# Per-expert PSUM banks for the slot-to-token lookup and the expert down-projection

A Trainium2 kernel in raw Bass, reviewed for correctness before it was run.

## The reference

~~~python
import numpy as np
import jax
import jax.numpy as jnp
def _softmax(x, axis=-1):
    return jax.nn.softmax(x, axis=axis)
def _gelu(x):
    return jax.nn.gelu(x, approximate=True)
def _silu(x):
    return jax.nn.silu(x)
def _sigmoid(x):
    return jax.nn.sigmoid(x)
def _layernorm(x, axis=-1, eps=1e-05):
    m = jnp.mean(x, axis=axis, keepdims=True)
    v = jnp.var(x, axis=axis, keepdims=True)
    return (x - m) / jnp.sqrt(v + eps)
def _scatter_add(tgt, idx, src, axis=0):
    return tgt.at[idx].add(src)
def _segment_sum(src, seg, n):
    return jax.ops.segment_sum(src, seg, n)
kernel_name = 'mk_metaformer_d1_conv_nchw512_r4_369be5'
def setup_inputs(seed: int=0):
    np.random.seed(seed)
    _w = jnp.asarray
    def _rec_inputs():
        import jax
        import jax.numpy as jnp
        _gk = jax.random.key(seed)
        x = -0.000125 + 0.9999 * jax.random.normal(jax.random.fold_in(_gk, 1), (16, 128, 16, 16), jnp.float32)
        return x
    x = _rec_inputs()
    def _L0_conv_setup():
        import jax, jax.numpy as jnp
        import numpy as np
        EPS = 1e-08
        def _compute_W(V, C, eps=EPS):
            W = jnp.eye(C, dtype=V.dtype)
            def step(W, v):
                v = v / (jnp.linalg.norm(v) + eps)
                W = W - 2.0 * jnp.outer(v, v @ W)
                return (W, None)
            W, _ = jax.lax.scan(step, W, V)
            return W
        key = jax.random.key(seed)
        k1, k2 = jax.random.split(key)
        x = jax.random.normal(k1, (16, 128, 16, 16), dtype=jnp.float32)
        V = jax.random.normal(k2, (32, 128), dtype=jnp.float32)
        return {'x': x, 'V': V}
    _L0_conv_all = _L0_conv_setup()
    _L0_conv_in = {k: v for k, v in _L0_conv_all.items() if k in ('V',)}
    del _L0_conv_all
    def _L0_ffn_setup():
        import jax, jax.numpy as jnp
        import numpy as np
        NUM_EXPERTS = 32
        GROUP_SIZE = 4
        NUM_GROUPS = NUM_EXPERTS // GROUP_SIZE
        C_CAP = 1.0
        key = jax.random.key(seed)
        ks = jax.random.split(key, 5)
        B, S, H = (16, 512, 128)
        D_FF = int(H * 4 * (2.0 / 3.0))
        x = jax.random.normal(ks[0], (B, S, H), dtype=jnp.float32)
        W_router = jax.random.normal(ks[1], (H, NUM_EXPERTS), dtype=jnp.float32) * (1.0 / np.sqrt(H))
        b_router = jnp.zeros((NUM_EXPERTS,), dtype=jnp.float32)
        W_up = jax.random.normal(ks[2], (NUM_GROUPS, H, D_FF), dtype=jnp.float32) * (1.0 / np.sqrt(H))
        b_up = jnp.zeros((NUM_GROUPS, D_FF), dtype=jnp.float32)
        W_down = jax.random.normal(ks[3], (NUM_EXPERTS, D_FF, H), dtype=jnp.float32) * (1.0 / np.sqrt(D_FF))
        b_down = jnp.zeros((NUM_EXPERTS, H), dtype=jnp.float32)
        return {'x': x, 'W_router': W_router, 'b_router': b_router, 'W_up': W_up, 'b_up': b_up, 'W_down': W_down, 'b_down': b_down}
    _L0_ffn_all = _L0_ffn_setup()
    _L0_ffn_in = {k: v for k, v in _L0_ffn_all.items() if k in ('W_router', 'b_router', 'W_up', 'b_up', 'W_down', 'b_down')}
    del _L0_ffn_all
    return {'x': x, 'L0_conv_V': _L0_conv_in['V'], 'L0_ffn_W_router': _L0_ffn_in['W_router'], 'L0_ffn_b_router': _L0_ffn_in['b_router'], 'L0_ffn_W_up': _L0_ffn_in['W_up'], 'L0_ffn_b_up': _L0_ffn_in['b_up'], 'L0_ffn_W_down': _L0_ffn_in['W_down'], 'L0_ffn_b_down': _L0_ffn_in['b_down']}
def reference(x, L0_conv_V, L0_ffn_W_router, L0_ffn_b_router, L0_ffn_W_up, L0_ffn_b_up, L0_ffn_W_down, L0_ffn_b_down):
    import jax
    import jax.numpy as jnp
    def _L0_conv_ref(x, V):
        import jax, jax.numpy as jnp
        import numpy as np
        EPS = 1e-08
        def _compute_W(V, C, eps=EPS):
            W = jnp.eye(C, dtype=V.dtype)
            def step(W, v):
                v = v / (jnp.linalg.norm(v) + eps)
                W = W - 2.0 * jnp.outer(v, v @ W)
                return (W, None)
            W, _ = jax.lax.scan(step, W, V)
            return W
        B, C, H, Wd = x.shape
        W = _compute_W(V, C)
        return jnp.einsum('oc,bchw->bohw', W, x)
    def _L0_ffn_ref(x, W_router, b_router, W_up, b_up, W_down, b_down):
        import jax, jax.numpy as jnp
        import numpy as np
        NUM_EXPERTS = 32
        GROUP_SIZE = 4
        NUM_GROUPS = NUM_EXPERTS // GROUP_SIZE
        C_CAP = 1.0
        B, S, H = x.shape
        bs = B * S
        E = NUM_EXPERTS
        k = min(int(bs * C_CAP) // E, bs)
        xf = x.reshape(bs, H)
        h = xf @ W_router + b_router
        Sm = jax.nn.softmax(h, axis=-1)
        G_ek, idx_ek = jax.lax.top_k(Sm.T, k)
        tokens = xf[idx_ek]
        D_FF = W_up.shape[-1]
        tok_g = tokens.reshape(NUM_GROUPS, GROUP_SIZE, k, H)
        up = jnp.einsum('gjkh,ghf->gjkf', tok_g, W_up) + b_up[:, None, None, :]
        act = jax.nn.silu(up).reshape(E, k, D_FF)
        Eout = jnp.einsum('ekf,efh->ekh', act, W_down) + b_down[:, None, :]
        weighted = G_ek[..., None] * Eout
        y = jnp.zeros((bs, H), dtype=x.dtype).at[idx_ek.reshape(-1)].add(weighted.reshape(-1, H))
        return y.reshape(B, S, H)
    def _gn(v, G=32, eps=1e-05):
        B_, C_, H_, W_ = v.shape
        g = v.reshape(B_, G, C_ // G, H_, W_)
        m = jnp.mean(g, axis=(2, 3, 4), keepdims=True)
        s = jnp.var(g, axis=(2, 3, 4), keepdims=True)
        return ((g - m) / jnp.sqrt(s + eps)).reshape(v.shape)
    def _ln_c(v, eps=1e-06):
        m = jnp.mean(v, axis=1, keepdims=True)
        s = jnp.var(v, axis=1, keepdims=True)
        return (v - m) / jnp.sqrt(s + eps)
    def _ln_t(v, eps=1e-05):
        m = jnp.mean(v, axis=-1, keepdims=True)
        s = jnp.var(v, axis=-1, keepdims=True)
        return (v - m) / jnp.sqrt(s + eps)
    def _to_tokens(v):
        B_, C_, H_, W_ = v.shape
        return v.reshape(B_, C_, H_ * W_).transpose(0, 2, 1)
    def _from_tokens(t, like):
        B_, C_, H_, W_ = like.shape
        return t.transpose(0, 2, 1).reshape(B_, C_, H_, W_)
    x = x + _L0_conv_ref(_ln_c(x), L0_conv_V)
    t = _to_tokens(x)
    t = t + _L0_ffn_ref(_ln_t(t), L0_ffn_W_router, L0_ffn_b_router, L0_ffn_W_up, L0_ffn_b_up, L0_ffn_W_down, L0_ffn_b_down)
    x = _from_tokens(t, x)
    return x
_drawn_inputs = setup_inputs
def setup_inputs(seed=0):
    import zlib
    import numpy as np
    out = dict(_drawn_inputs(seed))
    spreads = {'L0_ffn_b_router': (0.0, 0.8), 'L0_ffn_b_up': (0.0, 0.8), 'L0_ffn_b_down': (0.0, 0.765)}
    factors = {}
    for name, (base, spread) in spreads.items():
        noise = np.random.default_rng([zlib.crc32(name.encode()), seed]).standard_normal(out[name].shape)
        drawn = base * np.exp(spread * noise) if base else spread * noise
        out[name] = jnp.asarray(drawn.astype(out[name].dtype))
    for name, factor in factors.items():
        out[name] = (out[name] * factor).astype(out[name].dtype)
    return out
~~~

## The kernel before

This version failed with a data race:

~~~text
PsumBankConflict: PSUM bank conflict (core 0): DVE READ(PZ) and the earlier PE WRITE(PZ) both use PSUM bank 0, partitions 0-31, and nothing orders them: the earlier instruction is PE instruction #152 and engine DVE is only synchronized with PE instructions through #151. Two engines may not access one 2048-byte PSUM bank within the same 32-partition quadrant at the same time, reads included and whether or not their bytes overlap (here partitions 0-127 on PE and 0-127 on DVE): the bank is one single-ported RAM per partition and the hardware does not arbitrate. On trn2 the NEFF runs to completion and NRT reports TRAINIUM_NC_ERROR_TYPE_PSUM_COLLISION (NRT_EXEC_COMPLETED_WITH_ERR, code 1004), a colliding read can return corrupted data and a colliding Activation or DVE write is mostly dropped; measured for every pairing of a PE write, an Activation read or write and a DVE read or write in one block, clean across quadrants and across banks. Order the two with a semaphore wait, or put them on different banks. (neuron-cc's scheduler fences such pairs, in a pass concourse does not run; Tile serializes the accesses to each PSUM bank.)
Prior Instruction I-1614 :  PE Matmult wait:S[onehot_ready]>=2 out=[dt.float32@PZ_set+256:[[2048, 128], [1, 129]]] in=[dt.bfloat16@cum_set+130:[[1040, 32], [1, 129]], dt.bfloat16@onehot_set+128:[[1024, 32], [1, 128]]] start_tensor_calc=True stop_tensor_calc=True tile_size=(32, 128) tile_position=(0, 0) 
[cut]
~~~

~~~python
import numpy as np
from contextlib import ExitStack
import concourse.bass as bass
from concourse import mybir
IMAGES, C, SIDE = 16, 128, 16
PIX = SIDE * SIDE
TOK = IMAGES * PIX
E = 32
K = TOK // E
GROUPS = 8
PER = E // GROUPS
DFF = 341
HH = 32
P = 128
CH = TOK // 512
TPC = 4
TILES = TOK // P
ROW = C + E
FF = [(0, 128), (128, 128), (256, DFF - 256)]
FR = DFF - 256
LEVELS = 5
FLOOR = 2.0 ** -102
EXP_ROUNDS = 7
MAN_ROUNDS = 23
C32 = {}
_at = 0
for _n, _w in [("ident", P), ("centre", P), ("two_eye", HH), ("merge", LEVELS * HH), ("tile_start", 1), ("slot_col", 1)]:
    C32[_n] = (_at, _at + _w)
    _at += _w
C32_COLS = _at
C16 = {}
_at = 0
for _n, _w in [("ident", P), ("tri", P), ("slots", P), ("keep", CH * P)]:
    C16[_n] = (_at, _at + _w)
    _at += _w
C16_COLS = _at
CH16 = {"same_expert": (0, P), "earlier_u": (P, 2 * P), "earlier_tile": (2 * P, 3 * P)}
CH16_COLS = 3 * P
def constants():
    from ml_dtypes import bfloat16
    i = np.arange(P)
    a = np.zeros((P, C32_COLS), np.float32)
    a[:, slice(*C32["ident"])] = np.eye(P)
    a[:, slice(*C32["centre"])] = np.eye(P) - 1.0 / P
    a[:HH, slice(*C32["two_eye"])] = 2 * np.eye(HH)
    r = np.arange(HH)
    for l in range(LEVELS):
        m = (r[:, None] >> (l + 1) == r[None, :] >> (l + 1)) & ((r[:, None] >> l & 1) == 0) & ((r[None, :] >> l & 1) == 1)
        a[:HH, C32["merge"][0] + l * HH:C32["merge"][0] + (l + 1) * HH] = m.T
    a[:, C32["tile_start"][0]] = (i % TILES) * P
    a[:, C32["slot_col"][0]] = i
    b = np.zeros((P, C16_COLS), np.float32)
    b[:, slice(*C16["ident"])] = np.eye(P)
    b[:, slice(*C16["tri"])] = i[:, None] <= i[None, :]
    b[:, slice(*C16["slots"])] = i[None, :]
    b[:, slice(*C16["keep"])] = (np.arange(CH * P) % P != 0)[None, :]
    h = np.zeros((P, CH16_COLS), np.float16)
    u, e = i // E, i % E
    h[:, 0:P] = e[:, None] == e[None, :]
    h[:, P:2 * P] = (e[:, None] == e[None, :]) & (u[:, None] < u[None, :])
    q, t = i // TILES, i % TILES
    h[:, 2 * P:] = (q[:, None] == q[None, :]) & (t[:, None] < t[None, :])
    return a, b.astype(bfloat16), h
def metaformer_block(nc, x, V, w_router, b_router, w_up, b_up, w_down, b_down, c32, c16, ch16, out):
    f32, bf16, f16, i32 = mybir.dt.float32, mybir.dt.bfloat16, mybir.dt.float16, mybir.dt.int32
    ALU, ACT, AX = mybir.AluOpType, mybir.ActivationFunctionType, mybir.AxisListType
    rows = nc.dram_tensor("token_rows", (TOK, ROW), f32, kind="Internal").ap()
    acc = [nc.dram_tensor(f"acc{i}", (TOK, C), f32, kind="Internal").ap() for i in range(2)]
    ctx = ExitStack()
    with ctx:
        def sb(name, shape, dt=f32):
            return ctx.enter_context(nc.sbuf_tensor(name, shape, dt))
        def pb(name, shape, dt=f32):
            return ctx.enter_context(nc.psum_tensor(name, shape, dt))
        def sem(name):
            return ctx.enter_context(nc.semaphore(name))
        k32 = sb("k32", [P, C32_COLS])
        k16 = sb("k16", [P, C16_COLS], bf16)
        kh16 = sb("kh16", [P, CH16_COLS], f16)
        def c_(name, n=P):
            return k32[0:n, slice(*C32[name])]
        ident, centre = c_("ident"), c_("centre")
        ident16 = k16[:, slice(*C16["ident"])]
        tri16 = k16[:, slice(*C16["tri"])]
        slots16 = k16[:, slice(*C16["slots"])]
        keep16 = k16[:, slice(*C16["keep"])]
        same_expert = kh16[:, 0:P]
        earlier_u = kh16[:, P:2 * P]
        earlier_tile = kh16[:, 2 * P:3 * P]
        X = sb("X", [P, CH, 512])
        v_raw = sb("v_raw", [HH, C])
        v_n = sb("v_n", [HH, C])
        v_sq = sb("v_sq", [HH, C])
        v_norm = sb("v_norm", [HH, 2])
        v_t = sb("v_t", [P, HH])
        gm = sb("gm", [HH, LEVELS, HH])
        Tm = sb("Tm", [HH, HH])
        Tt = sb("Tt", [HH, HH])
        Am = sb("Am", [HH, HH])
        b1 = sb("b1", [HH, C])
        b2 = sb("b2", [HH, C])
        wT = sb("wT", [P, P])
        wM = sb("wM", [P, P])
        router = sb("router", [P, E])
        router_b = sb("router_b", [P, E])
        wb = sb("wb", [P, E])
        stage_w = sb("stage_w", [P, C + 2 * E])
        bn1 = sb("bn1", [P, 2, TPC, 6])
        mv1 = sb("mv1", [P, 2, TPC, 2])
        rs1 = sb("rs1", [P, CH, TPC])
        ve1 = sb("ve1", [P, 2, TPC])
        bn2 = sb("bn2", [P, 2, TPC, 6])
        mv2 = sb("mv2", [P, 2, TPC, 2])
        rs2 = sb("rs2", [P, CH, TPC])
        nb2 = sb("nb2", [P, CH, TPC])
        ve2 = sb("ve2", [P, 2, TPC])
        mhalf = sb("mhalf", [P, TPC])
        xT = sb("xT", [P, 2, TPC, C])
        x1 = sb("x1", [P, TILES, C])
        xf = sb("xf", [P, TILES, C])
        lg = sb("lg", [P, 2, TPC, E])
        mx = sb("mx", [P, 2, TPC])
        pr = sb("pr", [P, 2, TPC, E])
        sm = sb("sm", [P, 2, TPC])
        rsm = sb("rsm", [P, 2, TPC])
        S = sb("S", [P, TILES, E])
        key = sb("key", [P, CH, P])
        junk = sb("junk", [P, CH * P], bf16)
        cand = sb("cand", [P, 1])
        step = sb("step", [P, 1])
        hit = sb("hit", [P, 1])
        cnt = sb("cnt", [P, 1], f16)
        gt = sb("gt", [P, CH * P], bf16)
        eq = sb("eq", [P, CH * P], bf16)
        rank = sb("rank", [P, CH, P], bf16)
        tie_tot = sb("tie_tot", [P, CH], f16)
        tie_inc = sb("tie_inc", [P, CH], f16)
        tie_exc = sb("tie_exc", [P, CH], f16)
        one8 = sb("one8", [P, CH])
        lim = sb("lim", [P, CH])
        tie_ok = sb("tie_ok", [P, CH, P], bf16)
        sel = sb("sel", [P, CH * P], bf16)
        selT = sb("selT", [P, E, TILES], bf16)
        tot = sb("tot", [P, GROUPS], f16)
        base = sb("base", [P, GROUPS])
        bend = sb("bend", [P, GROUPS])
        cum = sb("cum", [P, GROUPS, P + 2], bf16)
        after = sb("after", [P, GROUPS, P], bf16)
        onehot = sb("onehot", [P, GROUPS, P], bf16)
        junk2 = sb("junk2", [P, P], bf16)
        below = sb("below", [P, E])
        idx = sb("idx", [P, E], i32)
        wup = sb("wup", [P, GROUPS, DFF])
        bup = sb("bup", [P, 3, GROUPS])
        wdn = sb("wdn", [P, E, 2, C])
        wdn2 = sb("wdn2", [FR + 1, E, C])
        xg = sb("xg", [P, E, ROW])
        xgT = sb("xgT", [P, 2, 512])
        act = sb("act", [P, 2, 3, 512])
        eo = X[:, :, :].rearrange("p g (q c) -> p (g q) c", c=C)
        zero = sb("zero", [P, 1024])
        y0, y1, ysum, yo = x1, xf, x1, X
        PZ = pb("PZ", [P, 4, 512])
        PT = pb("PT", [P, 2, 512])
        PM = pb("PM", [P, 2, 512])
        s_const = sem("constants_loaded")
        s_v = sem("v_loaded")
        s_router = sem("router_loaded")
        s_x = [sem(f"x_loaded{g}") for g in range(CH)]
        s_wup = sem("w_up_loaded")
        s_wdn = sem("w_down_loaded")
        s_bup = sem("b_up_loaded")
        s_zero = sem("zero_ready")
        s_set = sem("w_setup_pe")
        s_setv = sem("w_setup_dve")
        s_seta = sem("w_setup_act")
        s_fill = sem("fills_ready")
        s_wst = sem("stage_w_ready")
        dch = sem("dve_chain")
        ach = sem("act_chain")
        pch = sem("pool_chain")
        s_xt = sem("x_transposed")
        s_xts = sem("x_transposed_in_sbuf")
        s_z = sem("mixed_ready")
        s_st1 = sem("channel_stats_ready")
        s_rs1 = sem("channel_rstd_ready")
        s_x1 = sem("residual_ready")
        s_st2 = sem("token_stats_ready")
        s_rs2 = sem("token_rstd_ready")
        s_xf = sem("normalised_ready")
        s_zfree = sem("mixed_used")
        s_lg = sem("logits_ready")
        s_exp = sem("exp_ready")
        s_S = sem("softmax_ready")
        s_sT = sem("softmax_transposed")
        s_key = sem("keys_ready")
        s_rows_x = sem("rows_x_stored")
        s_rows_s = sem("rows_s_stored")
        s_acc0 = sem("acc0_filled")
        s_acc1 = sem("acc1_filled")
        s_cnt = sem("counts_ready")
        s_sum = sem("count_sums_ready")
        s_tie = sem("tie_totals_ready")
        s_tieb = sem("tie_bases_ready")
        s_sel = sem("selection_ready")
        s_selp = sem("selection_transposed")
        s_selT = sem("selection_transposed_in_sbuf")
        s_cum = sem("prefix_counts_ready")
        s_tot = sem("tile_totals_ready")
        s_base = sem("tile_bases_ready")
        s_oh = sem("onehot_ready")
        s_find = sem("slot_rows_ready")
        s_idx = sem("indices_ready")
        s_g = [sem(f"gathered{g}") for g in range(GROUPS)]
        s_gT = sem("gathered_transposed")
        s_gTs = sem("gathered_transposed_in_sbuf")
        s_up = sem("up_ready")
        s_act = sem("activated")
        s_dn = sem("down_ready")
        s_eo = sem("expert_out_ready")
        s_sc = [sem(f"scattered{i}") for i in range(2)]
        s_y = [sem(f"y_loaded{g}") for g in range(CH)]
        s_ys = sem("y_summed")
        s_yT = sem("y_transposed")
        s_yo = sem("y_out_ready")
        s_out = sem("out_stored")
        block = ctx.enter_context(nc.Block())
        x_v = x.rearrange("(g b) c n -> g c b n", b=2)
        out_v = out.rearrange("(g b) c n -> g c b n", b=2)
        rows_v = rows.rearrange("(g u p) c -> g p u c", u=TPC, p=P)
        acc_v = [a.rearrange("(g u p) c -> g p u c", u=TPC, p=P) for a in acc]
        def per_chunk(t, g):
            return t[:, g * TPC:(g + 1) * TPC, :]
        @block.sync
        def _(sp):
            sp.dma_start(v_raw[:, :], V).then_inc(s_v, 16)
            sp.dma_start(k32[:, :], c32).then_inc(s_const, 16)
            for g in range(CH):
                sp.dma_start(X[:, g, :].rearrange("p (b n) -> p b n", b=2), x_v[g]).then_inc(s_x[g], 16)
                if g == 0:
                    sp.dma_start(k16[:, :], c16).then_inc(s_const, 16)
                    sp.dma_start(kh16[:, :], ch16).then_inc(s_const, 16)
            sp.dma_start(wup[:, :, :], w_up.rearrange("g c f -> c g f")).then_inc(s_wup, 16)
            for j, (f0, fn) in enumerate(FF):
                sp.dma_start(bup[0:fn, j, :], b_up[f0:f0 + fn, :]).then_inc(s_bup, 16)
            for j in range(2):
                sp.dma_start(wdn[:, :, j, :], w_down[:, j * P:(j + 1) * P, :].rearrange("e f c -> f e c")).then_inc(s_wdn, 16)
            sp.dma_start(wdn2[0:FR, :, :], w_down[:, 2 * P:DFF, :].rearrange("e f c -> f e c")).then_inc(s_wdn, 16)
            sp.dma_start(wdn2[FR:FR + 1, :, :], b_down.rearrange("(o e) c -> o e c", o=1)).then_inc(s_wdn, 16)
            sp.wait_ge(s_zero, 1)
            for q in range(4):
                sp.dma_start(acc[1][q * 1024:(q + 1) * 1024, :].rearrange("(p k) c -> p (k c)", p=P), zero[:, :]).then_inc(s_acc1, 16)
            for g in range(CH):
                sp.wait_ge(s_xf, TPC * (g + 1))
                sp.dma_start(rows_v[g, :, :, 0:C], per_chunk(xf, g)).then_inc(s_rows_x, 16)
            for i in range(2):
                sp.wait_ge(s_sc[i], 16 * (E // 2))
            for g in range(CH):
                sp.dma_start(per_chunk(y0, g), acc_v[0][g]).then_inc(s_y[g], 16)
                if g == 0:
                    sp.wait_ge(s_rows_x, 16 * CH)
                sp.dma_start(per_chunk(y1, g), acc_v[1][g]).then_inc(s_y[g], 16)
            for g in range(CH):
                sp.wait_ge(s_yo, g + 1)
                sp.dma_start(out_v[g], yo[:, g, :].rearrange("p (b n) -> p b n", b=2)).then_inc(s_out, 16)
            sp.wait_ge(s_out, 16 * CH)
        @block.gpsimd
        def _(pool):
            nch = [0]
            def link(ins):
                nch[0] += 1
                ins.then_inc(pch, 1)
                pool.wait_ge(pch, nch[0])
            nc.gpsimd.memset(zero[:, :], 0.0).then_inc(s_zero, 1)
            nc.gpsimd.memset(one8[:, :], 1.0).then_inc(s_fill, 1)
            nc.gpsimd.memset(act[:, :, :, :], 1.0).then_inc(s_fill, 1)
            link(nc.gpsimd.memset(mhalf[:, :], -0.5))
            for g in range(CH + 1):
                if g < CH:
                    pool.wait_ge(s_st1, g + 1)
                    link(nc.gpsimd.tensor_scalar(ve1[:, g % 2, :], mv1[:, g % 2, :, 1], 1e-6, None, ALU.add))
                    nc.gpsimd.tensor_tensor(rs1[:, g, :], ve1[:, g % 2, :], mhalf[:, :], ALU.pow).then_inc(s_rs1, 1)
                if g >= 1:
                    h = g - 1
                    pool.wait_ge(s_st2, h + 1)
                    link(nc.gpsimd.tensor_scalar(ve2[:, h % 2, :], mv2[:, h % 2, :, 1], 1e-5, None, ALU.add))
                    link(nc.gpsimd.tensor_tensor(rs2[:, h, :], ve2[:, h % 2, :], mhalf[:, :], ALU.pow))
                    link(nc.gpsimd.tensor_tensor(nb2[:, h, :], mv2[:, h % 2, :, 0], rs2[:, h, :], ALU.mult))
                    nc.gpsimd.tensor_scalar(nb2[:, h, :], nb2[:, h, :], -1.0, None, ALU.mult).then_inc(s_rs2, 1)
            for g in range(CH):
                pool.wait_ge(s_x1, TPC * (g + 1))
                pool.dma_start(acc_v[0][g], per_chunk(x1, g)).then_inc(s_acc0, 16)
            for g in range(CH):
                pool.wait_ge(s_S, g + 1)
                pool.dma_start(rows_v[g, :, :, C:ROW], per_chunk(S, g)).then_inc(s_rows_s, 16)
            def gather(g):
                pool.wait_ge(s_idx, g + 1)
                for e in range(g * PER, (g + 1) * PER):
                    nc.gpsimd.indirect_dma_start(
                        out=xg[:, e, :], out_offset=None, in_=rows[:, :],
                        in_offset=bass.IndirectOffsetOnAxis(ap=idx[:, e:e + 1], axis=0)).then_inc(s_g[g], 16)
            def scatter(g):
                for e in range(g * PER, (g + 1) * PER):
                    pool.wait_ge(s_eo, e + 1)
                    if e >= 2:
                        pool.wait_ge(s_sc[e % 2], 16 * (e // 2))
                    nc.gpsimd.indirect_dma_start(
                        out=acc[e % 2][:, :], out_offset=bass.IndirectOffsetOnAxis(ap=idx[:, e:e + 1], axis=0),
                        in_=eo[:, e, :], in_offset=None, compute_op=ALU.add).then_inc(s_sc[e % 2], 16)
            pool.wait_ge(s_rows_x, 16 * CH)
            pool.wait_ge(s_rows_s, 16 * CH)
            gather(0)
            gather(1)
            pool.wait_ge(s_acc0, 16 * CH)
            pool.wait_ge(s_acc1, 16 * 4)
            for g in range(GROUPS):
                if g + 2 < GROUPS:
                    gather(g + 2)
                scatter(g)
        @block.scalar
        def _(a):
            nch = [0]
            def link(ins):
                nch[0] += 1
                ins.then_inc(ach, 1)
                a.wait_ge(ach, nch[0])
            a.dma_start(router[:, :], w_router).then_inc(s_router, 16)
            a.dma_start(router_b[:, :], b_router.rearrange("(o e) -> o e", o=1).to_broadcast([P, E])).then_inc(s_router, 16)
            a.wait_ge(s_v, 16)
            link(nc.scalar.activation(v_sq[:, :], v_raw[:, :], ACT.Square, accum_out=v_norm[:, 0:1]))
            nc.scalar.activation(v_norm[:, 1:2], v_norm[:, 0:1], ACT.Sqrt).then_inc(s_seta, 1)
            def normalise(g):
                a.wait_ge(s_rs2, g + 1)
                for u in range(TPC):
                    nc.scalar.activation(xf[:, g * TPC + u, :], x1[:, g * TPC + u, :], ACT.Identity,
                                         bias=nb2[:, g, u:u + 1], scale=rs2[:, g, u:u + 1]).then_inc(s_xf, 1)
            def exps(g):
                a.wait_ge(s_lg, g + 1)
                if g >= 2:
                    a.wait_ge(s_S, g - 1)
                nc.scalar.activation(pr[:, g % 2, :, :], lg[:, g % 2, :, :], ACT.Exp).then_inc(s_exp, 1)
            def copy_x(g):
                a.wait_ge(s_xt, g + 1)
                if g >= 2:
                    a.wait_ge(s_x1, TPC * (g - 1))
                nc.scalar.activation(xT[:, g % 2, :, :], PT[:, g % 2, :].rearrange("p (u c) -> p u c", u=TPC), ACT.Copy).then_inc(s_xts, 1)
            for g in range(CH + 2):
                if g < CH:
                    copy_x(g)
                if 1 <= g <= CH:
                    normalise(g - 1)
                if g >= 2:
                    exps(g - 2)
            for g in range(GROUPS):
                a.wait_ge(s_gT, g + 1)
                if g >= 2:
                    a.wait_ge(s_up, 3 * (g - 1))
                nc.scalar.activation(xgT[:, g % 2, :], PT[:, 0, :], ACT.Copy).then_inc(s_gTs, 1)
                if g == 0:
                    a.wait_ge(s_bup, 48)
                    a.wait_ge(s_fill, 2)
                for j, (f0, fn) in enumerate(FF):
                    a.wait_ge(s_up, 3 * g + j + 1)
                    if g >= 2 and j == 0:
                        a.wait_ge(s_dn, PER * (g - 1))
                    src = PT[0:fn, 1, :] if (3 * g + j) % 2 == 0 else PM[0:fn, 0, :]
                    nc.scalar.activation(act[0:fn, g % 2, j, :], src, ACT.Silu, bias=bup[0:fn, j, g:g + 1]).then_inc(s_act, 1)
            for g in range(CH):
                a.wait_ge(s_yT, g + 1)
                nc.scalar.activation(yo[:, g, :], PT[:, g % 2, :], ACT.Copy).then_inc(s_yo, 1)
        @block.vector
        def _(v):
            nch = [0]
            def link(ins):
                nch[0] += 1
                ins.then_inc(dch, 1)
                v.wait_ge(dch, nch[0])
            v.wait_ge(s_seta, 1)
            link(nc.vector.tensor_scalar(v_norm[:, 1:2], v_norm[:, 1:2], 1e-8, None, ALU.add))
            link(nc.vector.reciprocal(v_norm[:, 0:1], v_norm[:, 1:2]))
            nc.vector.tensor_scalar(v_n[:, :], v_raw[:, :], v_norm[:, 0:1], None, ALU.mult).then_inc(s_setv, 1)
            v.wait_ge(s_set, 1)
            nc.vector.tensor_copy(v_t[:, :], PM[:, 0, 0:HH]).then_inc(s_setv, 1)
            v.wait_ge(s_const, 48)
            nc.vector.tensor_copy(Tm[:, :], c_("two_eye", HH))
            nc.vector.tensor_copy(Tt[:, :], c_("two_eye", HH))
            v.wait_ge(s_set, 2)
            nc.vector.tensor_tensor(gm[:, :, :], PM[0:HH, 1, 0:HH].unsqueeze(1).to_broadcast([HH, LEVELS, HH]),
                                    c_("merge", HH).rearrange("p (l h) -> p l h", l=LEVELS), ALU.mult).then_inc(s_setv, 1)
            for l in range(LEVELS):
                v.wait_ge(s_set, 3 + 2 * l)
                nc.vector.tensor_copy(Am[:, :], PM[0:HH, 0, 0:HH]).then_inc(s_setv, 1)
                v.wait_ge(s_set, 4 + 2 * l)
                nc.vector.tensor_tensor(Tm[:, :], Tm[:, :], PM[0:HH, 1, 0:HH], ALU.subtract)
                nc.vector.tensor_tensor(Tt[:, :], Tt[:, :], PM[0:HH, 1, HH:2 * HH], ALU.subtract).then_inc(s_setv, 1)
            n = 2 + 2 * LEVELS
            v.wait_ge(s_set, n + 1)
            nc.vector.tensor_copy(b1[:, :], PM[0:HH, 0, 0:C])
            nc.vector.tensor_copy(b2[:, :], PM[0:HH, 0, C:2 * C]).then_inc(s_setv, 1)
            v.wait_ge(s_set, n + 2)
            nc.vector.tensor_tensor(wT[:, :], ident, PM[:, 1, 0:C], ALU.subtract)
            nc.vector.tensor_tensor(wM[:, :], ident, PM[:, 1, C:2 * C], ALU.subtract)
            nc.vector.tensor_copy(stage_w[:, C + E:C + 2 * E], PM[:, 1, 2 * C:2 * C + E]).then_inc(s_setv, 1)
            v.wait_ge(s_set, n + 3)
            nc.vector.tensor_copy(stage_w[:, 0:C], PM[:, 0, 0:C])
            nc.vector.tensor_copy(wb[:, :], PM[:, 0, C:C + E]).then_inc(s_setv, 1)
            v.wait_ge(s_set, n + 4)
            nc.vector.tensor_copy(stage_w[:, C:C + E], PM[:, 1, 0:E]).then_inc(s_wst, 1)
            def stats1(g):
                v.wait_ge(s_xts, g + 1)
                for u in range(TPC):
                    ins = nc.vector.bn_stats(bn1[:, g % 2, u, :], xT[:, g % 2, u, :])
                link(ins)
                if g >= 2:
                    v.wait_ge(s_rs1, g - 1)
                for u in range(TPC):
                    ins = nc.vector.bn_aggr(mv1[:, g % 2, u, :], bn1[:, g % 2, u, :])
                ins.then_inc(s_st1, 1)
            def zview(g, lo, n):
                return PZ[:, 2 * (g % 2):2 * (g % 2) + 2, 0:2 * (C + 2 * E)].rearrange("p k (w c) -> p k w c", w=2)[:, :, :, lo:lo + n]
            def residual(g):
                v.wait_ge(s_z, g + 1)
                v.wait_ge(s_rs1, g + 1)
                for u in range(TPC):
                    z = PZ[:, 2 * (g % 2) + u // 2, (u % 2) * (C + 2 * E):(u % 2) * (C + 2 * E) + C]
                    nc.vector.scalar_tensor_tensor(x1[:, g * TPC + u, :], z, rs1[:, g, u:u + 1], xT[:, g % 2, u, :],
                                                   ALU.mult, ALU.add).then_inc(s_x1, 1)
                v.wait_ge(s_x1, TPC * (g + 1))
                for u in range(TPC):
                    ins = nc.vector.bn_stats(bn2[:, g % 2, u, :], x1[:, g * TPC + u, :])
                link(ins)
                if g >= 2:
                    v.wait_ge(s_rs2, g - 1)
                for u in range(TPC):
                    ins = nc.vector.bn_aggr(mv2[:, g % 2, u, :], bn2[:, g % 2, u, :])
                ins.then_inc(s_st2, 1)
            def b4(t):
                return t.unsqueeze(2).to_broadcast([P, TPC, E])
            def b22(t):
                return t.rearrange("p (k w) -> p k w", k=2).unsqueeze(3).to_broadcast([P, 2, 2, E])
            def logits(g):
                L = lg[:, g % 2, :, :]
                L22 = L.rearrange("p (k w) e -> p k w e", k=2)
                link(nc.vector.tensor_tensor(L22, zview(g, C, E), b22(rs1[:, g, :]), ALU.mult))
                ins = nc.vector.tensor_tensor(L22, L22, zview(g, C + E, E), ALU.add)
                ins.then_inc(s_zfree, 1)
                v.wait_ge(s_zfree, g + 1)
                v.wait_ge(s_rs2, g + 1)
                link(nc.vector.tensor_tensor(L, L, b4(rs2[:, g, :]), ALU.mult))
                link(nc.vector.tensor_tensor(L, L, router_b[:, :].unsqueeze(1).to_broadcast([P, TPC, E]), ALU.add))
                link(nc.vector.tensor_reduce(mx[:, g % 2, :], L, AX.X, ALU.max))
                nc.vector.tensor_tensor(L, L, b4(mx[:, g % 2, :]), ALU.subtract).then_inc(s_lg, 1)
            def softmax(g):
                v.wait_ge(s_exp, g + 1)
                link(nc.vector.tensor_reduce(sm[:, g % 2, :], pr[:, g % 2, :, :], AX.X, ALU.add))
                link(nc.vector.reciprocal(rsm[:, g % 2, :], sm[:, g % 2, :]))
                nc.vector.tensor_tensor(per_chunk(S, g), pr[:, g % 2, :, :], b4(rsm[:, g % 2, :]), ALU.mult).then_inc(s_S, 1)
            def keys(g):
                v.wait_ge(s_sT, g + 1)
                nc.vector.tensor_scalar(key[:, g, :], PM[:, g % 2, 0:P], FLOOR, None, ALU.max).then_inc(s_key, 1)
            v.wait_ge(s_router, 32)
            for g in range(CH + 3):
                if g < CH:
                    stats1(g)
                if 1 <= g <= CH:
                    residual(g - 1)
                    logits(g - 1)
                if 2 <= g <= CH + 1:
                    softmax(g - 2)
                if g >= 3:
                    keys(g - 3)
            v.wait_ge(s_key, CH)
            link(nc.vector.memset(cand[:, :], FLOOR * 2.0 ** 64))
            keyf = key[:, :, :].rearrange("p g n -> p (g n)")
            def count():
                nc.vector.tensor_scalar(junk[:, :], keyf, cand[:, 0:1], None, ALU.is_ge, ALU.add, accum_out=cnt[:, 0:1]).then_inc(s_cnt, 1)
            for j in range(EXP_ROUNDS):
                count()
                v.wait_ge(s_sum, j + 1)
                f = 2.0 ** (2 ** (EXP_ROUNDS - 2 - j)) if j < EXP_ROUNDS - 1 else 1.0
                inv = 1.0 / f if j < EXP_ROUNDS - 1 else 0.5
                link(nc.vector.tensor_scalar(hit[:, :], PM[:, 0, 0:1], float(K), float(np.float32(f - inv)), ALU.is_ge, ALU.mult))
                link(nc.vector.scalar_tensor_tensor(cand[:, :], hit[:, :], inv, cand[:, :], ALU.add, ALU.mult))
            link(nc.vector.tensor_scalar(step[:, :], cand[:, :], 0.5, None, ALU.mult))
            link(nc.vector.tensor_scalar(cand[:, :], cand[:, :], 1.5, None, ALU.mult))
            base_n = nch[0]
            with v.Fori(0, MAN_ROUNDS - 1) as i:
                count()
                v.wait_ge(s_sum, i + EXP_ROUNDS + 1)
                nc.vector.tensor_scalar(hit[:, :], PM[:, 0, 0:1], float(K), 0.5, ALU.is_ge, ALU.subtract).then_inc(dch, 1)
                v.wait_ge(dch, i * 2 + base_n + 1)
                nc.vector.scalar_tensor_tensor(cand[:, :], hit[:, :], step[:, 0:1], cand[:, :], ALU.mult, ALU.add)
                nc.vector.tensor_scalar(step[:, :], step[:, :], 0.5, None, ALU.mult).then_inc(dch, 1)
                v.wait_ge(dch, i * 2 + base_n + 2)
            nch[0] = base_n + 2 * (MAN_ROUNDS - 1)
            count()
            v.wait_ge(s_sum, EXP_ROUNDS + MAN_ROUNDS)
            link(nc.vector.tensor_scalar(hit[:, :], PM[:, 0, 0:1], float(K), -1.0, ALU.is_ge, ALU.add))
            link(nc.vector.scalar_tensor_tensor(cand[:, :], hit[:, :], step[:, 0:1], cand[:, :], ALU.mult, ALU.add))
            nc.vector.tensor_scalar(gt[:, :], keyf, cand[:, 0:1], None, ALU.is_gt, ALU.add, accum_out=cnt[:, 0:1]).then_inc(s_cnt, 1)
            link(nc.vector.tensor_scalar(eq[:, :], keyf, cand[:, 0:1], None, ALU.is_equal))
            link(nc.vector.tensor_tensor_scan(rank[:, :, :].rearrange("p g n -> p (g n)"), keep16, eq[:, :], 0.0, ALU.mult, ALU.add))
            link(nc.vector.tensor_copy(tie_tot[:, :], rank[:, :, P - 1]))
            v.wait_ge(s_fill, 2)
            link(nc.vector.tensor_tensor_scan(tie_inc[:, :], one8[:, :], tie_tot[:, :], 0.0, ALU.mult, ALU.add))
            nc.vector.tensor_tensor(tie_exc[:, :], tie_inc[:, :], tie_tot[:, :], ALU.subtract).then_inc(s_tie, 1)
            v.wait_ge(s_tieb, 1)
            link(nc.vector.tensor_scalar(lim[:, :], PM[:, 1, 0:CH], -1.0, float(K), ALU.mult, ALU.add))
            link(nc.vector.tensor_scalar(lim[:, :], lim[:, :], PM[:, 0, 0:1], None, ALU.subtract))
            link(nc.vector.tensor_tensor(tie_ok[:, :, :], rank[:, :, :], lim[:, :].unsqueeze(2).to_broadcast([P, CH, P]), ALU.is_le))
            link(nc.vector.tensor_tensor(eq[:, :], eq[:, :], tie_ok[:, :, :].rearrange("p g n -> p (g n)"), ALU.mult))
            nc.vector.tensor_tensor(sel[:, :], gt[:, :], eq[:, :], ALU.add).then_inc(s_sel, 1)
            v.wait_ge(s_selp, 1)
            nc.vector.tensor_copy(selT[:, :, :].rearrange("p e (g u) -> p g u e", u=TPC),
                                  PT[:, 0, :].bitcast(bf16).rearrange("p (g u e) -> p g u e", g=CH, u=TPC)).then_inc(s_selT, 1)
            v.wait_ge(s_cum, 1)
            link(nc.vector.tensor_copy(tot[:, :], PZ[:, 0:2, :].rearrange("p k (g n) -> p (k g) n", n=P)[:, :, P - 1]))
            nc.vector.tensor_copy(cum[:, :, P:P + 1], c_("tile_start").unsqueeze(1).to_broadcast([P, GROUPS, 1])).then_inc(s_tot, 1)
            v.wait_ge(s_base, 1)
            link(nc.vector.tensor_copy(base[:, :], PM[:, 1, 0:GROUPS]))
            nc.vector.tensor_tensor(bend[:, :], base[:, :], tot[:, :], ALU.add)
            link(nc.vector.tensor_tensor(cum[:, :, 0:P], PZ[:, 0:2, :].rearrange("p k (g n) -> p (k g) n", n=P),
                                         base[:, :].unsqueeze(2).to_broadcast([P, GROUPS, P]), ALU.add))
            for g in range(GROUPS):
                link(nc.vector.tensor_scalar(after[:, g, :], slots16, base[:, g:g + 1], None, ALU.is_ge))
                nc.vector.scalar_tensor_tensor(onehot[:, g, :], slots16, bend[:, g:g + 1], after[:, g, :], ALU.is_lt, ALU.mult).then_inc(s_oh, 1)
            for g in range(GROUPS):
                o = (g % 2) * 256
                v.wait_ge(s_find, g + 1)
                for q in range(PER):
                    e = g * PER + q
                    ins = nc.vector.tensor_scalar(junk2[:, :], PZ[:, q, o:o + P], c_("slot_col"), None, ALU.is_le, ALU.add,
                                                  accum_out=below[:, e:e + 1])
                link(ins)
                nc.vector.tensor_tensor(idx[:, g * PER:(g + 1) * PER], below[:, g * PER:(g + 1) * PER], PZ[:, :, o + P], ALU.add).then_inc(s_idx, 1)
            for e in range(E):
                v.wait_ge(s_dn, e + 1)
                nc.vector.tensor_scalar(eo[:, e, :], PM[:, 1, (e % PER) * C:(e % PER + 1) * C], xg[:, e, C + e:C + e + 1], None, ALU.mult).then_inc(s_eo, 1)
            for g in range(CH):
                v.wait_ge(s_y[g], 32)
                nc.vector.tensor_tensor(per_chunk(ysum, g), per_chunk(y0, g), per_chunk(y1, g), ALU.add).then_inc(s_ys, 1)
        @block.tensor
        def _(pe):
            mm = nc.tensor.matmul
            pe.wait_ge(s_const, 48)
            pe.wait_ge(s_setv, 1)
            nc.tensor.transpose(PM[:, 0, 0:HH], v_n[:, :], c_("ident", HH)[:, 0:HH]).then_inc(s_set, 1)
            pe.wait_ge(s_setv, 2)
            mm(PM[0:HH, 1, 0:HH], v_t[:, :], v_t[:, :], start=True, stop=True).then_inc(s_set, 1)
            pe.wait_ge(s_setv, 3)
            for l in range(LEVELS):
                mm(PM[0:HH, 0, 0:HH], gm[:, l, :], Tm[:, :], start=True, stop=True).then_inc(s_set, 1)
                pe.wait_ge(s_setv, 4 + 2 * l)
                mm(PM[0:HH, 1, 0:HH], Tt[:, :], Am[:, :], start=True, stop=True)
                mm(PM[0:HH, 1, HH:2 * HH], Am[:, :], Tt[:, :], start=True, stop=True).then_inc(s_set, 1)
                pe.wait_ge(s_setv, 5 + 2 * l)
            n = 3 + 2 * LEVELS
            mm(PM[0:HH, 0, 0:C], Tt[:, :], v_n[:, :], start=True, stop=True)
            mm(PM[0:HH, 0, C:2 * C], Tm[:, :], v_n[:, :], start=True, stop=True).then_inc(s_set, 1)
            pe.wait_ge(s_setv, n + 1)
            pe.wait_ge(s_router, 32)
            mm(PM[:, 1, 0:C], v_n[:, :], b1[:, :], start=True, stop=True)
            mm(PM[:, 1, C:2 * C], v_n[:, :], b2[:, :], start=True, stop=True)
            mm(PM[:, 1, 2 * C:2 * C + E], centre, router[:, :], start=True, stop=True).then_inc(s_set, 1)
            pe.wait_ge(s_setv, n + 2)
            mm(PM[:, 0, 0:C], centre, wT[:, :], start=True, stop=True)
            mm(PM[:, 0, C:C + E], wM[:, :], stage_w[:, C + E:C + 2 * E], start=True, stop=True).then_inc(s_set, 1)
            pe.wait_ge(s_setv, n + 3)
            mm(PM[:, 1, 0:E], centre, wb[:, :], start=True, stop=True).then_inc(s_set, 1)
            def keys_transpose(g):
                pe.wait_ge(s_S, g + 1)
                if g >= 2:
                    pe.wait_ge(s_key, g - 1)
                nc.tensor.transpose(PM[:, g % 2, 0:P], per_chunk(S, g).rearrange("p u e -> p (u e)"), ident).then_inc(s_sT, 1)
            def x_transpose(g):
                pe.wait_ge(s_x[g], 16)
                if g >= 2:
                    pe.wait_ge(s_xts, g - 1)
                for u in range(TPC):
                    ins = nc.tensor.transpose(PT[:, g % 2, u * P:(u + 1) * P], X[:, g, u * P:(u + 1) * P], ident)
                ins.then_inc(s_xt, 1)
            x_transpose(0)
            x_transpose(1)
            pe.wait_ge(s_wst, 1)
            for g in range(CH + 2):
                if g < CH:
                    if g >= 2:
                        x_transpose(g)
                        pe.wait_ge(s_zfree, g - 1)
                    W_ = C + 2 * E
                    for u in range(TPC):
                        ins = mm(PZ[:, 2 * (g % 2) + u // 2, (u % 2) * W_:(u % 2 + 1) * W_], X[:, g, u * P:(u + 1) * P], stage_w[:, :],
                                 start=True, stop=True)
                    ins.then_inc(s_z, 1)
                if g >= 2:
                    keys_transpose(g - 2)
            pe.wait_ge(s_key, CH)
            with pe.Fori(0, EXP_ROUNDS + MAN_ROUNDS) as i:
                pe.wait_ge(s_cnt, i + 1)
                mm(PM[:, 0, 0:1], same_expert, cnt[:, 0:1], start=True, stop=True).then_inc(s_sum, 1)
            pe.wait_ge(s_cnt, EXP_ROUNDS + MAN_ROUNDS + 1)
            mm(PM[:, 0, 0:1], same_expert, cnt[:, 0:1], start=True, stop=True)
            pe.wait_ge(s_tie, 1)
            mm(PM[:, 1, 0:CH], same_expert, tie_exc[:, :], start=True, stop=False)
            mm(PM[:, 1, 0:CH], earlier_u, tie_tot[:, :], start=False, stop=True).then_inc(s_tieb, 1)
            pe.wait_ge(s_sel, 1)
            for g in range(CH):
                ins = nc.tensor.transpose(PT[:, 0, :].bitcast(bf16)[:, g * P:(g + 1) * P], sel[:, g * P:(g + 1) * P], ident16)
            ins.then_inc(s_selp, 1)
            pe.wait_ge(s_selT, 1)
            for g in range(GROUPS):
                ins = mm(PZ[:, g // 4, (g % 4) * P:(g % 4 + 1) * P], selT[:, g * PER:(g + 1) * PER, :].rearrange("p e t -> p (e t)"), tri16,
                         start=True, stop=True)
            ins.then_inc(s_cum, 1)
            pe.wait_ge(s_tot, 1)
            mm(PM[:, 1, 0:GROUPS], earlier_tile, tot[:, :], start=True, stop=True).then_inc(s_base, 1)
            for g in range(GROUPS):
                pe.wait_ge(s_oh, g + 1)
                if g >= 2:
                    pe.wait_ge(s_idx, g - 1)
                for q in range(PER):
                    r = slice(q * TILES, (q + 1) * TILES)
                    ins = mm(PZ[:, q, (g % 2) * 256:(g % 2) * 256 + P + 1], onehot[r, g, :], cum[r, g, 0:P + 1], start=True, stop=True)
                ins.then_inc(s_find, 1)
            def gathered_transpose(g):
                pe.wait_ge(s_g[g], 16 * PER)
                if g >= 1:
                    pe.wait_ge(s_gTs, g)
                for q in range(PER):
                    ins = nc.tensor.transpose(PT[:, 0, q * P:(q + 1) * P], xg[:, g * PER + q, 0:C], ident)
                ins.then_inc(s_gT, 1)
            def up(g):
                pe.wait_ge(s_gTs, g + 1)
                for j, (f0, fn) in enumerate(FF):
                    n = 3 * g + j
                    if n >= 2:
                        pe.wait_ge(s_act, n - 1)
                    dst = PT[0:fn, 1, :] if n % 2 == 0 else PM[0:fn, 0, :]
                    mm(dst, wup[:, g, f0:f0 + fn], xgT[:, g % 2, :], start=True, stop=True).then_inc(s_up, 1)
            def down(g):
                pe.wait_ge(s_act, 3 * (g + 1))
                for q in range(PER):
                    e = g * PER + q
                    if g >= 1:
                        pe.wait_ge(s_eo, e - PER + 1)
                    for j in range(3):
                        w = wdn[:, e, j, :] if j < 2 else wdn2[:, e, :]
                        k = P if j < 2 else FR + 1
                        ins = mm(PM[:, 1, q * C:(q + 1) * C], act[0:k, g % 2, j, q * P:(q + 1) * P], w, start=(j == 0), stop=(j == 2))
                    ins.then_inc(s_dn, 1)
            pe.wait_ge(s_wup, 16)
            pe.wait_ge(s_wdn, 64)
            for g in range(GROUPS + 1):
                if g < GROUPS:
                    gathered_transpose(g)
                    up(g)
                if g >= 1:
                    down(g - 1)
            for g in range(CH):
                pe.wait_ge(s_ys, g + 1)
                if g >= 2:
                    pe.wait_ge(s_yo, g - 1)
                for u in range(TPC):
                    ins = nc.tensor.transpose(PT[:, g % 2, u * P:(u + 1) * P], ysum[:, g * TPC + u, :], ident)
                ins.then_inc(s_yT, 1)
_INS = ["x", "L0_conv_V", "L0_ffn_W_router", "L0_ffn_b_router", "L0_ffn_W_up", "L0_ffn_b_up", "L0_ffn_W_down", "L0_ffn_b_down"]
def kernel(**inputs):
    import concourse.bacc as bacc
    from concourse.bass_utils import run_bass_kernel_spmd as run
    nc = bacc.Bacc("TRN2", target_bir_lowering=False, num_devices=1)
    arrays = {name: np.ascontiguousarray(inputs[name]) for name in _INS}
    arrays["x"] = arrays["x"].reshape(IMAGES, C, PIX)
    arrays["L0_ffn_b_up"] = np.ascontiguousarray(arrays["L0_ffn_b_up"].T)
    arrays.update(zip(("const_f32", "const_bf16", "const_f16"), constants()))
    args = [nc.dram_tensor(f"in_{n}", a.shape, mybir.dt.from_np(a.dtype), kind="ExternalInput").ap() for n, a in arrays.items()]
    out = nc.dram_tensor("out_0", (IMAGES, C, PIX), mybir.dt.float32, kind="ExternalOutput").ap()
    metaformer_block(nc, *args, out)
    r = run(nc, [{f"in_{n}": a for n, a in arrays.items()}], core_ids=[0])
    return r.results[0]["out_0"].reshape(IMAGES, C, SIDE, SIDE)
~~~

## The change

Each expert of a group of four gets its own PSUM bank of `PZ`, both when slot numbers are turned into token indices and when the down-projection is accumulated. PE refills a bank only after DVE has finished with the expert that used it four steps earlier. `s_find` and `s_idx` now count single experts instead of groups, so each gather can start as soon as its own index column exists. The aim is to remove the reported bank conflict while PE and DVE keep overlapping on different banks.

~~~diff
--- before.py
+++ after.py
@@ -293,10 +293,10 @@
             for g in range(CH):
                 pool.wait_ge(s_S, g + 1)
                 pool.dma_start(rows_v[g, :, :, C:ROW], per_chunk(S, g)).then_inc(s_rows_s, 16)
             def gather(g):
-                pool.wait_ge(s_idx, g + 1)
                 for e in range(g * PER, (g + 1) * PER):
+                    pool.wait_ge(s_idx, e + 1)
                     nc.gpsimd.indirect_dma_start(
                         out=xg[:, e, :], out_offset=None, in_=rows[:, :],
                         in_offset=bass.IndirectOffsetOnAxis(ap=idx[:, e:e + 1], axis=0)).then_inc(s_g[g], 16)
             def scatter(g):
@@ -523,20 +523,16 @@
                                          base[:, :].unsqueeze(2).to_broadcast([P, GROUPS, P]), ALU.add))
             for g in range(GROUPS):
                 link(nc.vector.tensor_scalar(after[:, g, :], slots16, base[:, g:g + 1], None, ALU.is_ge))
                 nc.vector.scalar_tensor_tensor(onehot[:, g, :], slots16, bend[:, g:g + 1], after[:, g, :], ALU.is_lt, ALU.mult).then_inc(s_oh, 1)
-            for g in range(GROUPS):
-                o = (g % 2) * 256
-                v.wait_ge(s_find, g + 1)
-                for q in range(PER):
-                    e = g * PER + q
-                    ins = nc.vector.tensor_scalar(junk2[:, :], PZ[:, q, o:o + P], c_("slot_col"), None, ALU.is_le, ALU.add,
-                                                  accum_out=below[:, e:e + 1])
-                link(ins)
-                nc.vector.tensor_tensor(idx[:, g * PER:(g + 1) * PER], below[:, g * PER:(g + 1) * PER], PZ[:, :, o + P], ALU.add).then_inc(s_idx, 1)
+            for e in range(E):
+                v.wait_ge(s_find, e + 1)
+                link(nc.vector.tensor_scalar(junk2[:, :], PZ[:, e % PER, 0:P], c_("slot_col"), None, ALU.is_le, ALU.add,
+                                             accum_out=below[:, e:e + 1]))
+                nc.vector.tensor_tensor(idx[:, e:e + 1], below[:, e:e + 1], PZ[:, e % PER, P:P + 1], ALU.add).then_inc(s_idx, 1)
             for e in range(E):
                 v.wait_ge(s_dn, e + 1)
-                nc.vector.tensor_scalar(eo[:, e, :], PM[:, 1, (e % PER) * C:(e % PER + 1) * C], xg[:, e, C + e:C + e + 1], None, ALU.mult).then_inc(s_eo, 1)
+                nc.vector.tensor_scalar(eo[:, e, :], PZ[:, e % PER, 0:C], xg[:, e, C + e:C + e + 1], None, ALU.mult).then_inc(s_eo, 1)
             for g in range(CH):
                 v.wait_ge(s_y[g], 32)
                 nc.vector.tensor_tensor(per_chunk(ysum, g), per_chunk(y0, g), per_chunk(y1, g), ALU.add).then_inc(s_ys, 1)
         @block.tensor
@@ -615,14 +611,13 @@
             pe.wait_ge(s_tot, 1)
             mm(PM[:, 1, 0:GROUPS], earlier_tile, tot[:, :], start=True, stop=True).then_inc(s_base, 1)
             for g in range(GROUPS):
                 pe.wait_ge(s_oh, g + 1)
-                if g >= 2:
-                    pe.wait_ge(s_idx, g - 1)
                 for q in range(PER):
+                    if g >= 1:
+                        pe.wait_ge(s_idx, (g - 1) * PER + q + 1)
                     r = slice(q * TILES, (q + 1) * TILES)
-                    ins = mm(PZ[:, q, (g % 2) * 256:(g % 2) * 256 + P + 1], onehot[r, g, :], cum[r, g, 0:P + 1], start=True, stop=True)
-                ins.then_inc(s_find, 1)
+                    mm(PZ[:, q, 0:P + 1], onehot[r, g, :], cum[r, g, 0:P + 1], start=True, stop=True).then_inc(s_find, 1)
             def gathered_transpose(g):
                 pe.wait_ge(s_g[g], 16 * PER)
                 if g >= 1:
                     pe.wait_ge(s_gTs, g)
@@ -645,10 +640,11 @@
                         pe.wait_ge(s_eo, e - PER + 1)
                     for j in range(3):
                         w = wdn[:, e, j, :] if j < 2 else wdn2[:, e, :]
                         k = P if j < 2 else FR + 1
-                        ins = mm(PM[:, 1, q * C:(q + 1) * C], act[0:k, g % 2, j, q * P:(q + 1) * P], w, start=(j == 0), stop=(j == 2))
+                        ins = mm(PZ[:, q, 0:C], act[0:k, g % 2, j, q * P:(q + 1) * P], w, start=(j == 0), stop=(j == 2))
                     ins.then_inc(s_dn, 1)
+            pe.wait_ge(s_idx, E)
             pe.wait_ge(s_wup, 16)
             pe.wait_ge(s_wdn, 64)
             for g in range(GROUPS + 1):
                 if g < GROUPS:
~~~

## The check

The check is the build for the chip, then a run in the instruction-level simulator with its race detector on. The run must end, and the outputs must be finite and agree with the reference within bounds. The ways it can end:

A. it passes
B. a data race: two accesses to the same memory (SBUF, PSUM or DRAM) that nothing orders, a PSUM bank conflict among them
C. a semaphore race: a wait that different increments can meet, or an increment or clear that is not ordered with a wait and can change what the wait sees
D. deadlock or hang: instructions wait on each other for ever, whether the build finds the cycle, the simulator stops, or the run times out
E. NaN or inf turns up in an output or on the way
F. wrong values: finite, but they differ from the reference by more than the check allows
G. a read of memory that was never written or still holds another tile's data, or an access out of bounds
H. the build refuses the kernel: no space, an operand or instruction that the hardware rules do not allow, or a check of the builder such as low-precision accumulation
I. the chip stops the program with an error

## The review, before the run

**How far the earlier run got.** Counting PE instructions: 25 setup, 32 x transposes, 32 mixes, 8 key transposes, 30 loop counts, 1 for `gt`, 2 tie, 8 selection transposes, 8 prefix and 1 base make 147. Numbers 148 to 151 are lookup group 0, and 152 is group 1, q=0. Everything before the lookup therefore ran under the detector. The lookup and all that follows it need proof.

**Lookup banks.**
- PE writes `PZ[:, q, 0:P + 1]` for e = 4g+q after `pe.wait_ge(s_idx, (g - 1) * PER + q + 1)`, which is e−3. That count is reached when the index of expert e−4, the last user of bank q, is done.
- Both DVE reads of that bank precede this increment. The `tensor_scalar` is linked, and the `tensor_tensor` carries `s_idx`.
- DVE waits `s_find >= e + 1`, and PE issues in the same e order. There are 32 increments on each side.
- For g=0, banks 0 and 1 were read by the linked `cum` addition before the first `s_oh`. Banks 2 and 3 were last read in the mix phase.
- Row tile q always writes bank q, so two row tiles never share a bank.

**Down-projection banks.**
- `pe.wait_ge(s_idx, E)` closes all lookup reads before the first `PZ[:, q, 0:C]` write.
- For g≥1, `pe.wait_ge(s_eo, e - PER + 1)` covers the previous reader of bank q.
- DVE reads after `s_dn >= e + 1`, which is attached to the j=2 matmul.
- Only one accumulation group is open per bank, and j=0 has `start=True`.

**Other PSUM.**
- Up output n alternates `PT` bank 1 and `PM` bank 0. The wait `s_act >= n - 1` covers n−2.
- `PT` bank 0 is refilled after `s_gTs >= g`.
- `PM` bank 1 is no longer used in this phase.
- In the tail, `PT` bank 1 was last read by n=22, and `down(7)` waits `s_act >= 24`. Later reuse waits `s_yo`.

**SBUF reuse.**
- `xgT` is guarded by `s_up >= 3*(g-1)` and `act` by `s_dn >= PER*(g-1)`. Both are exactly the completion of group g−2.
- `eo` and `yo` alias `X`. The chain from `s_sc` through SP, `s_y`, `s_ys` and `s_yT` orders the scatter reads before ACT overwrites them.
- `x1` and `xf` are reloaded after `s_sc`, which Pool reaches only after `s_acc0`, and after `s_rows_x` for `xf`.
- Gathers read `idx[:, e:e+1]` after `s_idx >= e + 1`. DVE then writes other columns only.

**Deadlock.** Lookup e+4 needs index e, which needs lookup e only. `gather(7)` comes after `scatter(4)` and so after `down(4)`. PE issues `down(4)` before `gathered_transpose(6)`, well ahead of `gathered_transpose(7)`. No cycle appears.

**DRAM.** Scatters into one accumulator are serialised by `s_sc[e % 2] >= 16 * (e // 2)`. The fills are awaited with 128 and 64. Indices within one expert are unique.

**Uninitialised data.** `act` is preset to 1.0, so row 85 is the bias row. `wdn2` row 85 holds `b_down`, and the j=2 contraction reads exactly 86 initialised rows. `cum` column 129 is unwritten and unread.

**Values.**
- Prefix counts are at most 128, and `tile_start` is at most 31·128. Both are exact in bf16.
- The number of positions with `cum <= slot`, plus the tile start, is the token index.
- The Householder merge gives T in upper-triangular form, so `wT` is Wᵀ and `wM` is W, as the stage weights require.
- The bisection covers 2^-102 upward and then 23 mantissa bits. Ties go to the lower token, as in `top_k`.
- The gate is `xg[:, e, C + e]`, which matches the row layout.

**Build.** The new operands are plain slices of fp32 PSUM. The `[P,1]` shapes match, and the bank total stays at eight.

**Least trusted.** The expert tail (gather, Silu, scatter-add) had not been reached by the failing run. A near tie at the 128th score could also pick a different token than the reference. With about 4096 tokens the mean gap there is near 4e-3 in the logit, against fp32 error around 1e-6, so such a swap is unlikely.

A 84%, B 5%, C 1%, D 2%, E 1%, F 5%, G 1%, H 1%, I 0%.

Forecast: A

## The result

The version passed the check.

## Why

The earlier run decides the central point. Its message names "PE instruction #152", with output `PZ_set+256` and inputs `cum_set+130` and `onehot_set+128`. With 130 columns per group in `cum` and 128 in `onehot`, that is group 1, q=0, writing the upper half of `PZ` bank 0. DVE was reading group 0 in the lower half of the same bank. The old `(g % 2) * 256` offset gave separate columns but not separate banks, and on group 1 PE waited for `s_oh` but not for `s_idx` (`if g >= 2`).

**Lookup.** Every expert of a group now has bank q, columns 0 to 128. Before refilling it PE executes `pe.wait_ge(s_idx, (g - 1) * PER + q + 1)`. For e = 4g+q this is e−3, the count reached once expert e−4 is finished. For e=4 it is 1, for e=31 it is 28. Both DVE reads of a bank come before that increment, because the first is linked and the second carries `s_idx`. One less in the wait would let PE write bank q while DVE still reads it, which is the reported conflict again.

**Changed unit of two semaphores.** `s_find` and `s_idx` now count experts, 32 increments each. Every waiter was converted: DVE with `v.wait_ge(s_find, e + 1)`, Pool with `pool.wait_ge(s_idx, e + 1)` inside the expert loop, and PE as above. Had Pool kept `pool.wait_ge(s_idx, g + 1)`, `gather(1)` could have started after two index columns, while it needs columns 4 to 7 (not run).

**Down-projection.** The old code put four experts in the columns of `PM` bank 1. PE could write expert e+1 there while DVE read expert e, since PE's wait covered only the expert four back. By the code this is a second conflict of the same kind, which the failing run never reached. `mm(PZ[:, q, 0:C], ...)` moves the experts to four banks, and `pe.wait_ge(s_eo, e - PER + 1)` now matches the reuse of a bank exactly.

**Hand-over between the two uses of `PZ`.** `down(0)` has no `s_eo` wait. Of the waits before it on PE, `gathered_transpose(1)` implies only `s_idx >= 8` through Pool's gathers, and the last lookup's own wait gives `s_idx >= 28`. Lookup reads for experts 28 to 31 could still be open. `pe.wait_ge(s_idx, E)` closes them; without that line nothing shown orders the two (not run).

**Progress.** PE reaches `pe.wait_ge(s_idx, E)` after issuing all 32 lookups. DVE needs only `s_find` and its own chain to supply the 32 increments, so there is no cycle.

**Values.** Index arithmetic stays in small integers: counts up to 128, tile starts up to 3968, tokens below 4096. The gate column `C + e`, the ones row for `b_down` and the serialised scatter-adds are untouched by the change, and the pass confirms them together.

The evidence does not separate the parts. No run shown has only the lookup fixed, or has the new banks without the `s_idx, E` wait. It also does not show how much margin the 128th-score cut-off or the output bounds have.

## On a chip

The Trainium skill's page on ScalarE activation LUTs gives measured errors for exp of up to 165 ULP, and the selection compares softmax values across tokens. Nothing shown says whether the simulator reproduces those bits, so a near tie at the 128th score could pick another token on a chip. No chip run is shown.

## The review in hindsight

The forecast was right. The deciding step was working the PE wait out per bank: "That count is reached when the index of expert e−4, the last user of bank q, is done", together with the check that both DVE reads precede that increment. Counting PE instructions to place #152 at group 1, q=0 also fixed which parts the earlier run had already exercised, and the printed operands agree with that count.

Two points were thinner than they look. The line on `pe.wait_ge(s_idx, E)` says that it closes the lookup reads, but does not show that no other chain does so; before `down(0)` the gathers imply only eight finished indices, and PE's own lookup waits only 28. The review also never says that the old down-projection layout had the same bank conflict, which is why that half of the change was needed.

The Householder merge and the logit gap of 4e-3 were asserted rather than derived. The pass covers the merge for this input, but the gap remains unmeasured.

## What to carry to other kernels

Two column halves of one PSUM bank on the same partitions are no double buffer between engines: the conflict is per bank and 32-partition quadrant, as the failing run reported and as the Trainium skill's page on PSUM states. When a buffer moves to other banks, check the refill wait against the last reader of that same bank, and check the hand-over from the bank's earlier use. When a semaphore changes from counting groups to counting items, list every wait on it and recompute each threshold.
